# A change to a kernel

A Trainium2 kernel in raw Bass. Each change is traced through the code before it is run; then its result is given, and at the end why.

## The inputs

The reference program's inputs, by name, type and shape:

~~~text
L0_attn_x: float32 [1, 4096, 512]
L0_attn_w_qkv: float32 [1536, 512]
L0_attn_w_out: float32 [512, 512]
L0_attn_w_c1: float32 [128, 512]
L0_attn_w_c2: float32 [1, 128]
L0_ffn_w_gate: int8 [512, 2048]
L0_ffn_w_up: int8 [512, 2048]
L0_ffn_w_down: int8 [2048, 512]
L0_ffn_s_gate: float32 [2048]
L0_ffn_s_up: float32 [2048]
L0_ffn_s_down: float32 [512]
~~~

## The kernel

This version passes the check below. Parts that the changes do not touch are left out, as marked.

~~~python
from contextlib import ExitStack
import concourse.bass as bass
from concourse import mybir
F32 = mybir.dt.float32
F16 = mybir.dt.float16
BF16 = mybir.dt.bfloat16
I32 = mybir.dt.int32
ALU = mybir.AluOpType
ACT = mybir.ActivationFunctionType
AX = mybir.AxisListType
P = 128
EMB = 512
HEADS = 16
HEAD_DIM = EMB // HEADS
HALF = HEAD_DIM // 2
WINDOW = 64
REACH = WINDOW + 32
INTER = 2048
EPS = 1e-5
SCALE = float(HEAD_DIM) ** -0.5
KC = EMB // P
TILE = 512
NB = TILE // P
HG = 4
NG = HEADS // HG
STEPS = NB * NG
# ... lines 27 to 31 left out
def done(kind, instruction, steps=1):
    instruction.then_inc(kind[0], steps)
def wait(kind, eng, tile, n):
    sem, per_tile = kind
    value = tile * per_tile + (n + 1)
    if isinstance(value, int) and value <= 0:
        return
    eng.wait_ge(sem, value)
def free_view(ap, dims, offset=0):
    return bass.AP(ap.tensor, ap.offset + offset, [list(ap.ap[0])] + [list(d) for d in dims])
def build(nc, x, xT, w_qkvT, w_outT, w_gate, w_up, w_down, s_gate, s_up, s_down, rope, mask_mid, mask_first, unit,
          out):
    I8 = mybir.dt.int8
    w_gate, w_up, w_down = (w.bitcast(I8) for w in (w_gate, w_up, w_down))
    S = x.shape[0]
    NT = S // TILE
    ctx = ExitStack()
    with ctx:
        def sb(name, shape, dt):
            return ctx.enter_context(nc.sbuf_tensor(name, shape, dt))
        def sem(name):
            return ctx.enter_context(nc.semaphore(name))
        wqkv = sb("wqkv", [P, KC, 3 * EMB], F32)
        w_sums = sb("w_sums", [P, 3, KC // 2, EMB], F32)
        wout = sb("wout", [P, KC, EMB], F32)
        wg = sb("wg", [P, KC, INTER], F16)
        wu = sb("wu", [P, KC, INTER], F16)
# ... lines 59 to 82 left out
        v_own = sb("v_own", [P, NB, HEADS, 2, HEAD_DIM], F16)
        v_cross = sb("v_cross", [P, NB + 1, HEADS, 2, HEAD_DIM], F16)
        probs = sb("probs", [P, 2, HG, P], F32)
        row_sum = sb("row_sum", [P, 2, HG], F32)
        v_ratio = sb("v_ratio", [P, 2], F32)
        v_scale = sb("v_scale", [P, 2], F32)
# ... lines 89 to 93 left out
        ffn_tmp = sb("ffn_tmp", [P, 2, TILE], F32)
# ... lines 95 to 106 left out
        x_rows = qkT[:, 0:2, :, :].rearrange("p s h c -> p (s h c)").bitcast(F32).rearrange("p (b n) -> p b n", b=NB)
# ... lines 108 to 114 left out
        o_rows = v_own[:, :, :, :, :].rearrange("p b h z d -> p (b h z d)").bitcast(F32)\
# ... lines 116 to 128 left out
        rope_other = [fuse32[:, i * EMB:(i + 1) * EMB] for i in range(4)]
        wd32 = wd[:, :, :].rearrange("p s n -> p (s n)").bitcast(F32)
        first_rope_other = [wd32[:, (NB + i) * EMB:(NB + i + 1) * EMB] for i in range(4)]
        bank = [ctx.enter_context(nc.psum_tensor(f"bank{i}", [P, 512], F32)) for i in range(8)]
        bank32 = [b[:, :] for b in bank]
        S_BANKS, O_BANK = (4, 6, 5), 7
# ... lines 135 to 139 left out
        DOWN_BANKS = (5, 7)
        FIRST_PARTS = (2, 2, 1, 1)
# ... lines 142 to 147 stand in the diff
        qk_done = ev("qk_done", NB)
        first_product = ev("first_product", 2)
        second_product = ev("second_product", 2)
        fifth_product = ev("fifth_product", 2)
        sixth_product = ev("sixth_product", 2)
        seventh_product = ev("seventh_product", 2)
        scores_done = ev("scores_done", STEPS)
        pv_done = ev("pv_done", STEPS)
        gate_done = ev("gate_done", STEPS)
        up_done = ev("up_done", STEPS)
# ... lines 158 to 162 left out
        proj_done = ev("proj_done", NB)
        v_high = ev("v_high", NB)
# ... lines 165 to 172 left out
        x_summed = ev("x_summed", 8)
# ... lines 174 to 189 stand in the diff
        rope_read = ev("rope_read", NB)
        rope_done = ev("rope_done", NB)
        qk_low = ev("qk_low", NB)
        first_qk_low = sem("first_qk_low")
# ... lines 194 to 197 left out
        fuse_low = ev("fuse_low", STEPS)
        sum_inverted = ev("sum_inverted", STEPS)
        probs_ready = ev("probs_ready", STEPS)
        probs_low = ev("probs_low", STEPS)
        v_low = ev("v_low", NB)
# ... lines 203 to 206 left out
        proj_read = ev("proj_read", NB)
# ... lines 208 to 224 left out
        passed = sem("passed")
# ... lines 226 to 231 left out
        wout_in, wffn_in, const_in, sdown_in = sem("wout_in"), sem("wffn_in"), sem("const_in"), sem("sdown_in")
# ... lines 233 to 261 left out
        def wait_xT(eng, a, j):
            if isinstance(a, int) and a == 0 and j < 2:
                for k in range(KC):
                    eng.wait_ge(first_xT_in[k], 16)
            else:
                wait(xT_in[j], eng, a - 1 if j < 2 else a, 15)
        def qk_banks(j, ffn):
            even, odd = (QK_BANKS if ffn else FIRST_QK_BANKS)[j]
# ... lines 270 to 279 stand in the diff
            flat = (ffn_tmp[:, :, :].rearrange("p a n -> p (a n)"), probs[:, :, :, :].rearrange("p a h c -> p (a h c)"))[i]
            return flat.rearrange("p (s k t) -> p s k t", s=4, k=KC // 2)
# ... lines 282 to 285 left out
        def w_quarters():
            low, high = slice(0, KC // 2), slice(KC // 2, KC)
# ... lines 288 to 301 stand in the diff
        V_FIRST, V_FIFTH, V_SIXTH, V_THIRD, V_SEVENTH, V_SECOND, V_FOURTH = range(7)
# ... lines 303 to 306 left out
        def added_o(i, s):
            if i == 0:
                return wg[:, s, SWAPPED:2 * SWAPPED].bitcast(F32).rearrange("p (k t) -> p k t", k=KC // 2)
            return x1T[:, 0, :, :].rearrange("p k t -> p (k t)").bitcast(F32)\
                .rearrange("p (s k t) -> p s k t", s=4, k=KC // 2)[:, s, :, :]
# ... lines 312 to 315 left out
        def added_out(n):
# ... lines 317 to 325 stand in the diff
            return bank32[FIRST_PROJ_BANKS[j]]
# ... lines 327 to 374 left out
        def _(sp):
# ... lines 376 to 396 left out
            def first_turn_qk(j):
# ... lines 398 to 400 left out
                for part in range(FIRST_PARTS[j]):
                    for z in range(2):
                        at = (z * HEADS + part * heads) * P
                        sp.dma_start_transpose(turned_block(z, j)[:, part * heads:(part + 1) * heads, :],
                                               split_flat[j % 2][:, at:at + heads * P]).then_inc(first_qkT_in[j][part], 16)
            def first_turn_one(j, z):
# ... lines 407 to 410 left out
                sp.sem_inc(passed, 1)
# ... lines 412 to 417 stand in the diff
                                 v_own[src, j, :, :, :].rearrange("p h z d -> p (h z d)")).then_inc(v_cross_in[j][0], 16)
            def load_rows(a, j):
                if j == 0:
                    wait(scores_done, sp, a, 2 * NG - 1)
                sp.dma_start(x_rows[:, j, :], x[bass.ds(a * TILE + j * P, P), :]).then_inc(rows_in, 16)
# ... lines 423 to 514 left out
        def _(pool):
# ... lines 516 to 531 left out
            def keep_x1(a, j, ffn):
# ... lines 533 to 538 left out
                pool.sem_inc(passed, 1)
                done(x1_moved, pool.tensor_copy(x1[:, j, :], rows_place(ffn)[:, j, :]))
            def sum_first_x(i):
                sums = x_sums(i)
                front_low, front_high, back_low, back_high = x_quarters(i)
                before_it = 4 * (1 - i)
# ... lines 545 to 581 stand in the diff
                last.then_inc(w_summed, 1)
            def add_out_weights(a, f, n):
                low_left, low_right, high_left, high_right = out_quarters()
                if n == 0:
                    wait(up_done, pool, f, 3)
# ... lines 587 to 611 left out
            def reload_columns(a):
                wait(proj_done, pool, a, NB - 1)
                pool.sem_inc(passed, 1)
# ... lines 615 to 626 stand in the diff
                    last = pool.tensor_tensor(*low_operands(j, i, ffn), ALU.subtract)
# ... lines 628 to 640 left out
            def first():
# ... lines 642 to 656 left out
                for i in range(FIRST_TURNED):
# ... lines 658 to 672 stand in the diff
                for j in range(2, NB):
                    keep_x1(a, j, ffn)
            def body(t, attn, ffn, more, loads=False):
# ... lines 676 to 679 left out
                for s in range(STEPS):
                    if attn and s:
# ... lines 682 to 689 stand in the diff
                        add_front_o(a, f, s - 11)
                    if loads and s in (6, 8, 10, 12):
                        if s == 6:
                            wait(qk_low, pool, 0, NB - 1)
                            pool.sem_inc(passed, 1)
                            wait(pv_done, pool, 0, STEPS - 1)
# ... lines 696 to 701 left out
                if attn:
                    for j in range(NB):
# ... lines 704 to 711 stand in the diff
# ... lines 712 to 724 left out
        def _(pe):
            def product(dst, pairs, onto=False):
                for i, (lhsT, rhs) in enumerate(pairs):
                    last = pe.matmul(dst, lhsT, rhs, start=(i == 0 and not onto), stop=(i == len(pairs) - 1),
                                     skip_group_check=onto)
                return last
            def quarter(dst, lhsT, rhs, onto=False):
                return product(dst, [(lhsT[:, k, :], rhs[:, k, :]) for k in range(KC // 2)], onto)
# ... lines 733 to 766 left out
            def pair_second(a, i):
                front_low, front_high, back_low, back_high = x_quarters(i)
                low_even, odd_less_even, high_even, high_odd = w_quarters()
                done(second_product, quarter(pair_banks(i)[0], front_high, high_even))
# ... lines 771 to 783 stand in the diff
                done(qk_done, quarter(pair_banks(i)[1], x_sums(i)[:, 3, :, :], high_odd, True))
# ... lines 785 to 791 stand in the diff
                wait(*((proj_read, pe, a - 1, NB - 1) if i == 0 else (down_read, pe, a - 2, NB - 1)))
                pair_first(a, i)
                wait(x_summed, pe, a - 1, 7)
# ... lines 795 to 800 left out
            def values_first(a, i):
                front_low, front_high, back_low, back_high = x_quarters(i)
                low_left, right_less_left, high_left, high_right = v_quarters()
                wait(rope_read, pe, a, i)
                done(v_product[i], quarter(v_places(i)[3], front_low, low_left))
# ... lines 806 to 823 stand in the diff
                done(v_product[i], quarter(v_places(i)[0], front_high, high_left))
            def values_fourth(a, i):
# ... lines 826 to 835 stand in the diff
                values_seventh(a, 0)
                values_sixth(a, 1)
                values_second(a, 0)
                values_fourth(a, 0)
                values_third(a, 1)
                values_seventh(a, 1)
                scores(a, 0, True)
                scores(a, 1, True)
                values_second(a, 1)
                values_fourth(a, 1)
# ... lines 846 to 913 left out
            def project_o(a, j, ffn):
# ... lines 915 to 917 left out
                wait(*((rope_read, pe, a, NB - 1), (probs_ready, pe, a, STEPS - 1), (probs_ready, pe, a, STEPS - 3),
# ... lines 919 to 945 stand in the diff
                done(xmax_spread, pe.matmul(bank32[0][:, 0:P], free_view(next_max[:, :], [[0, P]]), unit_rows[:, :],
# ... lines 947 to 975 left out
            def first():
# ... lines 977 to 1027 left out
                wait(x_summed, pe, a, 3)
                pe.wait_ge(w_summed, 3)
                pair_fifth(a + 1, 1)
                pair_sixth(a + 1, 1)
# ... lines 1032 to 1037 stand in the diff
                    project_values(a)
                for s in range(STEPS):
# ... lines 1040 to 1047 left out
                    if s == 0:
                        pe.wait_ge(wffn_in, 2 * 16)
                        for half in range(2):
# ... lines 1051 to 1058 stand in the diff
                        wait(v_added, pe, a - 1, 2 * s + 1)
                    elif s == 1:
                        wait(proj_read, pe, f, 3)
# ... lines 1062 to 1083 left out
                        spread_maximum(a)
# ... lines 1085 to 1090 stand in the diff
            def copy(dst, src, scale=1.0):
                return act.activation(dst, src, ACT.Copy, scale=scale)
# ... lines 1093 to 1101 left out
            def split_high(a, j, ffn, parts=range(4)):
                wait(rope_done, act, a, j)
                if j >= 2:
                    wait_qkT(act, a, j - 2)
                for i in parts:
                    z, odd = i // 2, i % 2
                    src = free_view(rope_place(j, ffn)[2 * odd], [[HALF, HEADS], [0, 2], [1, HALF]], z * EMB // 2)
                    twice = slice(0, 2) if z == 0 else slice(0, 4, 2)
                    done(qk_high, copy(qk_split[j % 2][:, z, :, twice, odd * HALF:(odd + 1) * HALF], src))
            def keep_v(a, j, ffn):
# ... lines 1112 to 1118 stand in the diff
                wait(v_done, act, a, j)
                done(v_high, copy(v_own[:, j, :, 0, :], v_bank(j).rearrange("p (h d) -> p h d", h=HEADS),
                                  v_scale[:, 1:2]))
            def keep_value_product(a, i, dst, src, n):
                wait(v_product[i], act, a - 1, n)
                done(v_products_kept[i], copy(dst, src, v_scale[:, 1:2]))
# ... lines 1125 to 1137 stand in the diff
                copy(v_cross[0:WINDOW, 0, :, :, :].rearrange("p h z d -> p (h z d)"),
# ... lines 1139 to 1142 left out
            def keep_fifth(a, i):
                wait(fifth_product, act, a - 1, turn_of(i))
                done(products_kept, copy(kept_products(i)[1], pair_banks(i)[1]))
            def keep_sixth(a, i):
                wait(sixth_product, act, a - 1, turn_of(i))
                done(products_kept, copy(kept_products(i)[2], pair_banks(i)[2]))
# ... lines 1149 to 1165 stand in the diff
                wait(bias_done, act, a, s)
# ... lines 1167 to 1217 left out
            def body(t, attn, ffn, more):
                a, f = t, t - 1
                if attn:
                    keep_values_first(a, 0)
# ... lines 1222 to 1235 stand in the diff
                    exponentials(a, 1, ffn)
                for s in range(STEPS):
                    if attn and s >= 2 and s % 2 == 0:
                        keep_probs_high(a, s - 1, ffn)
                    if attn and s >= 2:
# ... lines 1241 to 1246 stand in the diff
                    if attn and s == 0:
# ... lines 1248 to 1250 left out
                    if s:
# ... lines 1252 to 1267 stand in the diff
                    if more and j == 2:
# ... lines 1269 to 1297 left out
        def _(dve):
# ... lines 1299 to 1349 left out
            def add_back_o(a, n):
# ... lines 1351 to 1360 left out
                else:
# ... lines 1362 to 1405 stand in the diff
                                                      in0=v_bank(j).rearrange("p (h d) -> p h d", h=HEADS),
# ... lines 1407 to 1466 left out
            def start_x1(a, j, ffn):
                wait(proj_read, dve, a, j)
                moments(ln1_chain, a, 3 * j, rows_place(ffn)[:, j, :], j % 2)
# ... lines 1470 to 1530 left out
            def sum_x(a, f):
                wait(fuse_low, dve, f, STEPS - 1)
                wait(probs_low, dve, a - 1, STEPS - 1)
# ... lines 1534 to 1551 stand in the diff
                    wait(xmax_spread, dve, a - 1, 0)
# ... lines 1553 to 1667 left out
            def front(t, more, attn=True):
# ... lines 1669 to 1688 left out
                swiglu(f, STEPS - 1)
# ... lines 1690 to 1712 stand in the diff
# ... lines 1713 to 1833 left out
    row, column = np.arange(WINDOW)[:, None], np.arange(P)[None, :]
# ... lines 1835 to 1861 left out
~~~

## The check

Each version is built for the chip and then run in the instruction-level simulator with its race detector on. The run must end, and the outputs must be finite and agree with the reference within bounds. A version can fail by a data race, a semaphore race, a deadlock, NaN or inf, wrong values, a read of memory that it has not written, or a refusal by the build. The simulator fills memory that was never written with NaN and refuses most reads of bytes that still belong to an earlier tile.

## Change 1, to the kernel above

~~~diff
--- before.py
+++ after.py
@@ -142,6 +142,7 @@
         LAST_HALVES = (slice(0, 3 * EMB // 4), slice(3 * EMB // 4, EMB))
         STORED_HALVES = (slice(0, EMB // 2), slice(EMB // 2, EMB))
         LAST_BANKS = (6, 7)
+        kept_v_weights = nc.dram_tensor("kept_v_weights", (P, NB - 1, HEADS * HEAD_DIM), F32, kind="Internal").ap()
         def ev(name, per_tile):
             return sem(name), per_tile
         v_done = ev("v_done", NB)
@@ -174,16 +175,17 @@
         v_product = [ev(f"v_product{i}", 7) for i in range(2)]
         v_products_kept = [ev(f"v_products_kept{i}", 4) for i in range(2)]
         v_added = ev("v_added", NB)
-        v_weights_added = ev("v_weights_added", 3)
+        v_weights_added = sem("v_weights_added")
+        v_weights_kept = sem("v_weights_kept")
+        v_weights_in = ev("v_weights_in", 16)
         v_weights_lessened = sem("v_weights_lessened")
         o_product = ev("o_product", 12)
-        o_products_kept = ev("o_products_kept", 8)
-        o_summed = ev("o_summed", 8)
+        o_first_kept = ev("o_first_kept", 2)
+        o_summed = ev("o_summed", 16)
         front_o_added = ev("front_o_added", 4)
         back_o_added = ev("back_o_added", 4)
         out_weights_added = ev("out_weights_added", 4)
         columns_in = ev("columns_in", 32)
-        late_columns_in = ev("late_columns_in", 32)
         w_summed = sem("w_summed")
         k_carried = ev("k_carried", 1)
         tables_scaled = ev("tables_scaled", 1)
@@ -270,10 +272,12 @@
             return bank32[even], bank32[odd]
         def pair_banks(i):
             return qk_banks(2 * i, True) + qk_banks(2 * i + 1, True)
-        def late_rows(n):
-            return wg[:, n, LATE:].bitcast(F32)
+        def v_rows(j):
+            if j == NB - 1:
+                return v_cross[:, NB, :, :, :].rearrange("p h z d -> p (h z d)").bitcast(F32)
+            return ffn_tmp[:, 0, :] if j == 1 else y[:, j // 2, :]
         def kept_products(i):
-            return rope_other if i == 0 else [late_rows(n) for n in range(KC)]
+            return rope_other if i == 0 else [o_rows[:, n, :] for n in range(NB)]
         def turn_of(i):
             return i - 1
         def x_sums(i):
@@ -288,14 +292,13 @@
             even, odd = slice(0, EMB), slice(EMB, 2 * EMB)
             return wqkv[:, low, even], wqkv[:, low, odd], wqkv[:, high, even], wqkv[:, high, odd]
         HALF_EMB = EMB // 2
-        LATE = INTER // 2
         SWAPPED = 4 * P
         def v_quarters():
             low, high = slice(0, KC // 2), slice(KC // 2, KC)
             left, right = slice(2 * EMB, 2 * EMB + HALF_EMB), slice(2 * EMB + HALF_EMB, 3 * EMB)
             return wqkv[:, low, left], wqkv[:, low, right], wqkv[:, high, left], wqkv[:, high, right]
         def added_v_weights(n):
-            return wu[:, n, LATE:].bitcast(F32).rearrange("p (k t) -> p k t", k=KC // 2)
+            return v_cross[:, 1 + n, :, :, :].rearrange("p h z d -> p (h z d)").bitcast(F32)                .rearrange("p (k t) -> p k t", k=KC // 2)
         def v_places(i):
             front, back = bank32[2 * i], bank32[2 * i + 1]
             return front[:, 0:HALF_EMB], front[:, HALF_EMB:], back[:, 0:HALF_EMB], back[:, HALF_EMB:]
@@ -317,9 +320,26 @@
             home = (wg, wu)[n // 2]
             return home[:, n % 2 * (KC // 2):(n % 2 + 1) * (KC // 2), 0:SWAPPED].bitcast(F32)
         def o_places(i):
-            outer, inner = bank32[2 * i], bank32[2 * i + 1]
-            return outer[:, 0:HALF_EMB], outer[:, HALF_EMB:], inner[:, 0:HALF_EMB], inner[:, HALF_EMB:]
-        O_FIRST, O_SEVENTH, O_SIXTH, O_FOURTH, O_FIFTH, O_THIRD = range(6)
+            return tuple(bank32[b][:, 0:HALF_EMB] for b in ((0, 1, 4, 6), (2, 3, 4, 6))[i])
+        def o_kept_products(i):
+            flat = (ffn_tmp[:, :, :].rearrange("p a n -> p (a n)"), probs[:, :, :, :].rearrange("p a h c -> p (a h c)"))
+            first, third, fourth, second = [flat[part == 3 if i == 0 else part != 3][:, at * HALF_EMB:(at + 1) * HALF_EMB]
+                                            for part, at in enumerate(((0, 1, 2, 0), (1, 2, 3, 3))[i])]
+            return first, second, third, fourth
+        def o_kept_rows(i):
+            first, second, third, fourth = o_kept_products(i)
+            return (free_view(first, [[2 * HALF_EMB, 2], [1, HALF_EMB]]), free_view(third, [[HALF_EMB, 2], [1, HALF_EMB]]))
+        SUM_BACK_RIGHT = (0, 0)
+        SUM_FRONT_LEFT = (1, 4)
+        SUM_SECOND = (2, 1)
+        SUM_THIRD = (3, 3)
+        SUM_FOURTH = (4, 2)
+        SUM_BACK = (5, 5)
+        SUM_BACK_LEFT = (6, 6)
+        SUM_FRONT = (7, 7)
+        def wait_o_sum(eng, a, i, place):
+            wait(o_summed, eng, a - 1, 8 * i + place[i])
+        O_FIRST, O_SEVENTH, O_SECOND, O_SIXTH, O_FIFTH, O_FOURTH = range(6)
         def v_bank(j):
             return bank32[FIRST_V_BANKS[j]]
         def proj_bank(j):
@@ -412,6 +432,9 @@
                 sp.dma_start_transpose(turned_block(z, j), split_flat[j % 2][:, z * HEADS * P:(z + 1) * HEADS * P])\
                     .then_inc(first_qkT_in[j][0], 16)
             def cross_v(a, j):
+                if j == 0 and not (isinstance(a, int) and a == 0):
+                    wait(v_product[1], sp, a - 1, V_FOURTH)
+                    sp.sem_inc(passed, 1)
                 wait(v_low, sp, a, j)
                 for src, dst, b in ((slice(0, WINDOW), slice(WINDOW, P), j), (slice(WINDOW, P), slice(0, WINDOW), j + 1)):
                     sp.dma_start(v_cross[dst, b, :, :, :].rearrange("p h z d -> p (h z d)"),
@@ -545,37 +568,41 @@
                 wait(probs_low, pool, 0, STEPS - 1)
                 for j in (2 * i, 2 * i + 1):
                     wait_xT(pool, 1, j)
-                pool.tensor_tensor(sums[:, 0, :, :], back_low, back_high, ALU.add).then_inc(x_summed[0], 1)
-                pool.tensor_tensor(sums[:, 2, :, :], front_low, back_low, ALU.subtract).then_inc(x_summed[0], 1)
+                pool.tensor_tensor(sums[:, 1, :, :], back_low, back_high, ALU.add).then_inc(x_summed[0], 1)
+                pool.tensor_tensor(sums[:, 0, :, :], front_low, back_low, ALU.subtract).then_inc(x_summed[0], 1)
                 pool.wait_ge(x_summed[0], before_it + 1)
-                pool.tensor_tensor(sums[:, 1, :, :], sums[:, 0, :, :], front_low, ALU.subtract).then_inc(x_summed[0], 1)
+                pool.tensor_tensor(sums[:, 2, :, :], sums[:, 1, :, :], front_low, ALU.subtract).then_inc(x_summed[0], 1)
                 pool.wait_ge(x_summed[0], before_it + 3)
-                pool.tensor_tensor(sums[:, 3, :, :], front_high, sums[:, 1, :, :], ALU.subtract).then_inc(x_summed[0], 1)
+                pool.tensor_tensor(sums[:, 3, :, :], front_high, sums[:, 2, :, :], ALU.subtract).then_inc(x_summed[0], 1)
             def lessen_v_weights():
                 low_left, low_right, high_left, high_right = v_quarters()
                 wait(v_done, pool, 0, NB - 1)
                 pool.tensor_tensor(low_right, low_right, low_left, ALU.subtract).then_inc(v_weights_lessened, 1)
-            def add_v_weights(a, f):
+            def add_v_weights():
                 low_left, right_less_left, high_left, high_right = v_quarters()
                 second, third, fourth = (added_v_weights(n) for n in range(3))
-                if isinstance(a, int) and a == 1:
-                    pool.wait_ge(v_weights_lessened, 1)
-                else:
-                    wait(up_done, pool, f, STEPS - 1)
-                done(v_weights_added, pool.tensor_tensor(second, high_right, right_less_left, ALU.subtract))
-                wait(v_weights_added, pool, a - 1, 0)
-                done(v_weights_added, pool.tensor_tensor(fourth, high_left, second, ALU.subtract))
-                done(v_weights_added, pool.tensor_tensor(third, second, low_left, ALU.subtract))
+                wait(pv_done, pool, 0, STEPS - 1)
+                pool.wait_ge(v_weights_lessened, 1)
+                pool.tensor_tensor(second, high_right, right_less_left, ALU.subtract).then_inc(v_weights_added, 1)
+                pool.wait_ge(v_weights_added, 1)
+                pool.tensor_tensor(fourth, high_left, second, ALU.subtract).then_inc(v_weights_added, 1)
+                pool.tensor_tensor(third, second, low_left, ALU.subtract).then_inc(v_weights_in[0], 16)
+            def keep_v_weights():
+                pool.wait_ge(v_weights_added, 2)
+                pool.sem_inc(passed, 1)
+                pool.wait_ge(v_weights_in[0], 16)
+                for n in range(3):
+                    pool.dma_start(kept_v_weights[:, n], added_v_weights(n)).then_inc(v_weights_kept, 16)
             def sum_w(step):
                 low_even, low_odd, high_even, high_odd = w_quarters()
                 if step == 0:
-                    last = pool.tensor_tensor(w_sums[:, 1, :, :], high_odd, low_odd, ALU.subtract)
+                    last = pool.tensor_tensor(w_sums[:, 2, :, :], high_odd, low_odd, ALU.subtract)
                 elif step == 1:
                     pool.wait_ge(w_summed, 1)
-                    last = pool.tensor_tensor(w_sums[:, 0, :, :], w_sums[:, 1, :, :], low_even, ALU.add)
+                    last = pool.tensor_tensor(w_sums[:, 1, :, :], w_sums[:, 2, :, :], low_even, ALU.add)
                 elif step == 2:
                     pool.wait_ge(w_summed, 2)
-                    last = pool.tensor_tensor(w_sums[:, 2, :, :], high_even, w_sums[:, 0, :, :], ALU.subtract)
+                    last = pool.tensor_tensor(w_sums[:, 0, :, :], high_even, w_sums[:, 1, :, :], ALU.subtract)
                 else:
                     wait(qk_done, pool, 1, 1)
                     last = pool.tensor_tensor(low_odd, low_odd, low_even, ALU.subtract)
@@ -615,12 +642,6 @@
                 for src, dst, columns in ((w_gate, wg, slice(0, 2 * SWAPPED)), (w_up, wu, slice(0, SWAPPED))):
                     done(columns_in, pool.dma_start(dst[:, :, columns],
                                                     src.rearrange("(k p) n -> p k n", p=P)[:, :, columns]), 16)
-            def reload_late_columns(a, f, attn):
-                wait(*((v_low, pool, a, NB - 1) if attn else (proj_read, pool, f, NB - 1)))
-                pool.sem_inc(passed, 1)
-                for src, dst in ((w_gate, wg), (w_up, wu)):
-                    done(late_columns_in, pool.dma_start(dst[:, :, LATE:],
-                                                         src.rearrange("(k p) n -> p k n", p=P)[:, :, LATE:]), 16)
             def split_low(a, j, ffn, parts=range(4)):
                 for i in parts:
                     wait(qk_high, pool, a, 4 * j + i)
@@ -658,15 +679,15 @@
                     pool.wait_ge(first_probsT_in[i], 16 * STEPS // FIRST_TURNED)
                 wait(pv_done, pool, a, STEPS - 5)
                 for src, dst in ((w_gate, wg), (w_up, wu)):
-                    pool.dma_start(dst[:, :, 0:LATE], src.rearrange("(k p) n -> p k n", p=P)[:, :, 0:LATE])\
-                        .then_inc(wffn_in, 16)
+                    pool.dma_start(dst[:, :, :], src.rearrange("(k p) n -> p k n", p=P)).then_inc(wffn_in, 16)
                 sum_w(3)
                 sum_first_x(0)
                 split_low(a + 1, 0, True, range(2))
                 invert_deviation1(a, 2)
                 split_low(a + 1, 0, True, range(2, 4))
                 lessen_v_weights()
-                add_v_weights(a + 1, None)
+                add_v_weights()
+                keep_v_weights()
                 for j in range(2):
                     keep_x1(a, j, ffn)
                 invert_deviation1(a, 3)
@@ -682,8 +703,6 @@
                         split_probs(a, s - 1, ffn)
                     if s:
                         split_fuse(f, s - 1)
-                    if s == 2:
-                        reload_late_columns(a, f, attn)
                     if attn and 5 <= s < 9:
                         add_out_weights(a, f, s - 5)
                     if attn and 11 <= s < 15:
@@ -704,8 +723,6 @@
                         invert_deviation1(a, j)
                         if j == 1:
                             reload_columns(a)
-                if more:
-                    add_v_weights(a + 1, f)
                 for j in range(NB):
                     i = 2 + j % 2
                     wait(ln2_chain, pool, f, 4 * j + 3)
@@ -771,13 +788,13 @@
             def pair_fifth(a, i):
                 low_even, odd_less_even, high_even, high_odd = w_quarters()
                 pe.wait_ge(w_summed, 4)
-                done(fifth_product, quarter(pair_banks(i)[1], x_sums(i)[:, 0, :, :], odd_less_even))
+                done(fifth_product, quarter(pair_banks(i)[1], x_sums(i)[:, 1, :, :], odd_less_even))
             def pair_sixth(a, i):
                 wait(products_kept, pe, a - 1, 4 * turn_of(i))
-                done(sixth_product, quarter(pair_banks(i)[2], x_sums(i)[:, 1, :, :], w_sums[:, 0, :, :], True))
+                done(sixth_product, quarter(pair_banks(i)[2], x_sums(i)[:, 2, :, :], w_sums[:, 1, :, :], True))
             def pair_seventh(a, i):
                 wait(products_kept, pe, a - 1, 4 * turn_of(i) + 2)
-                done(seventh_product, quarter(pair_banks(i)[2], x_sums(i)[:, 2, :, :], w_sums[:, 1, :, :], True))
+                done(seventh_product, quarter(pair_banks(i)[2], x_sums(i)[:, 0, :, :], w_sums[:, 2, :, :], True))
             def pair_third(a, i):
                 low_even, odd_less_even, high_even, high_odd = w_quarters()
                 wait(products_kept, pe, a - 1, 4 * turn_of(i) + 1)
@@ -785,7 +802,7 @@
             def pair_fourth(a, i):
                 front_low, front_high, back_low, back_high = x_quarters(i)
                 wait(products_kept, pe, a - 1, 4 * turn_of(i) + 3)
-                done(qk_done, quarter(pair_banks(i)[2], back_high, w_sums[:, 2, :, :], True))
+                done(qk_done, quarter(pair_banks(i)[2], back_high, w_sums[:, 0, :, :], True))
             def project_pair(a, i):
                 for j in (2 * i, 2 * i + 1):
                     wait_xT(pe, a, j)
@@ -806,18 +823,19 @@
             def values_fifth(a, i):
                 low_left, right_less_left, high_left, high_right = v_quarters()
                 wait(x_summed, pe, a - 1, 7)
-                wait(v_weights_added, pe, a - 1, 2)
-                done(v_product[i], quarter(v_places(i)[1], x_sums(i)[:, 0, :, :], right_less_left))
+                pe.wait_ge(v_weights_lessened, 1)
+                done(v_product[i], quarter(v_places(i)[1], x_sums(i)[:, 1, :, :], right_less_left))
             def values_sixth(a, i):
                 wait(v_products_kept[i], pe, a - 1, 0)
-                done(v_product[i], quarter(v_places(i)[3], x_sums(i)[:, 1, :, :], added_v_weights(0), True))
+                wait(v_weights_in, pe, a - 1, 15)
+                done(v_product[i], quarter(v_places(i)[3], x_sums(i)[:, 2, :, :], added_v_weights(0), True))
             def values_third(a, i):
                 low_left, right_less_left, high_left, high_right = v_quarters()
                 wait(v_products_kept[i], pe, a - 1, 1)
                 done(v_product[i], quarter(v_places(i)[1], x_sums(i)[:, 3, :, :], high_right, True))
             def values_seventh(a, i):
                 wait(v_products_kept[i], pe, a - 1, 2)
-                done(v_product[i], quarter(v_places(i)[3], x_sums(i)[:, 2, :, :], added_v_weights(1), True))
+                done(v_product[i], quarter(v_places(i)[3], x_sums(i)[:, 0, :, :], added_v_weights(1), True))
             def values_second(a, i):
                 front_low, front_high, back_low, back_high = x_quarters(i)
                 low_left, right_less_left, high_left, high_right = v_quarters()
@@ -826,10 +844,11 @@
                 front_low, front_high, back_low, back_high = x_quarters(i)
                 wait(v_products_kept[i], pe, a - 1, 3)
                 done(v_product[i], quarter(v_places(i)[2], back_high, added_v_weights(2)))
-            def project_values(a):
+            def begin_values(a):
                 values_first(a, 0)
                 values_fifth(a, 0)
                 values_first(a, 1)
+            def project_values(a):
                 values_sixth(a, 0)
                 values_third(a, 0)
                 values_fifth(a, 1)
@@ -919,27 +938,34 @@
                        (probs_ready, pe, a, STEPS - 2))[j])
                 done(proj_done, product(proj_bank(j), [(o_rows[:, j, k * P:(k + 1) * P], wout[:, k, :]) for k in range(KC)]))
             def project_o_pair(a, i):
-                second, chain, third, other = o_places(i)
+                front_left, front_right, back_left, back_right = o_places(i)
                 front_low, front_high, back_low, back_high = o_quarters(i)
                 low_left, low_right, high_left, high_right = out_quarters()
                 added = front_o_added if i == 0 else back_o_added
+                def quarter(dst, lhsT, rhs):
+                    return product(dst, [(lhsT[:, k, :], rhs[:, k, :]) for k in range(KC // 2)])
                 wait(fused, pe, a - 1, STEPS - 2 + i)
                 wait(o_kept, pe, a, 4 * i + 1)
-                done(o_product, quarter(chain, front_low, low_left))
+                done(o_product, quarter(front_left, front_low, low_left))
                 wait(added, pe, a - 1, 1 - i)
+                if i == 0:
+                    wait(probs_ready, pe, a, STEPS - 1)
+                else:
+                    wait_o_sum(pe, a, 0, SUM_THIRD)
                 wait(out_weights_added, pe, a - 1, 3)
-                done(o_product, quarter(other, added_o(i, 2), added_out(2)))
+                done(o_product, quarter(back_right, added_o(i, 2), added_out(2)))
+                wait(o_first_kept, pe, a - 1, i)
+                done(o_product, quarter(front_left, front_high, high_left))
                 wait(added, pe, a - 1, 2)
-                wait(o_products_kept, pe, a - 1, 4 * i)
-                done(o_product, quarter(chain, added_o(i, 1), added_out(1), True))
-                wait(o_products_kept, pe, a - 1, 4 * i + 1)
-                done(o_product, quarter(other, back_high, added_out(3), True))
-                wait(o_products_kept, pe, a - 1, 4 * i + 2)
-                done(o_product, quarter(chain, added_o(i, 0), added_out(0), True))
+                if i:
+                    wait_o_sum(pe, a, 0, SUM_BACK_LEFT)
+                done(o_product, quarter(back_left, added_o(i, 1), added_out(1)))
+                done(o_product, quarter(front_right, added_o(i, 0), added_out(0)))
+                wait_o_sum(pe, a, i, SUM_SECOND)
+                done(o_product, quarter(back_left, back_high, added_out(3)))
                 wait(added, pe, a - 1, 3)
-                done(o_product, quarter(third, added_o(i, 3), high_right))
-                wait(o_products_kept, pe, a - 1, 4 * i + 3)
-                done(proj_done, quarter(second, front_high, high_left), 2)
+                wait_o_sum(pe, a, i, SUM_FOURTH)
+                done(proj_done, quarter(front_right, added_o(i, 3), high_right), 2)
             def spread_maximum(a):
                 wait(xmax_found, pe, a - 1, 0)
                 wait(proj_read, pe, a, 1)
@@ -1032,6 +1058,7 @@
                 pair_third(a + 1, 1)
                 pair_seventh(a + 1, 1)
                 pair_fourth(a + 1, 1)
+                begin_values(a + 1)
             def body(t, attn, ffn, more):
                 a, f = t, t - 1
                 if attn:
@@ -1051,8 +1078,6 @@
                             wait_x1T(pe, f, half)
                     if s == 0:
                         wait(columns_in, pe, f - 1, 31)
-                    if s == STEPS // 2:
-                        wait(late_columns_in, pe, f, 31)
                     if s >= 2:
                         wait(gated, pe, f, s - 2)
                     elif attn:
@@ -1085,6 +1110,7 @@
                 if more:
                     for i in range(2):
                         project_pair(a + 1, i)
+                    begin_values(a + 1)
             bodies(pe, first, body)
         @block.scalar
         def _(act):
@@ -1112,7 +1138,7 @@
                 if ffn:
                     wait(proj_done, act, a - 1, j)
                     wait(v_added, act, a - 1, j)
-                    done(v_high, copy(v_own[:, j, :, 0, :], late_rows(j).rearrange("p (h d) -> p h d", h=HEADS)))
+                    done(v_high, copy(v_own[:, j, :, 0, :], v_rows(j).rearrange("p (h d) -> p h d", h=HEADS)))
                     return
                 if j == 0:
                     act.wait_ge(v_setup, V_SETUP_STEPS)
@@ -1125,13 +1151,13 @@
             def keep_values_first(a, i):
                 if i == 0:
                     wait(pair_summed, act, a - 1, 3 * turn_of(1) + 2)
-                keep_value_product(a, i, late_rows(2 * i)[:, 0:HALF_EMB], v_places(i)[3], V_FIRST)
+                keep_value_product(a, i, v_rows(2 * i)[:, 0:HALF_EMB], v_places(i)[3], V_FIRST)
             def keep_values_fifth(a, i):
-                keep_value_product(a, i, late_rows(2 * i + 1)[:, HALF_EMB:], v_places(i)[1], V_FIFTH)
+                keep_value_product(a, i, v_rows(2 * i + 1)[:, HALF_EMB:], v_places(i)[1], V_FIFTH)
             def keep_values_sixth(a, i):
-                keep_value_product(a, i, late_rows(2 * i)[:, HALF_EMB:], v_places(i)[3], V_SIXTH)
+                keep_value_product(a, i, v_rows(2 * i)[:, HALF_EMB:], v_places(i)[3], V_SIXTH)
             def keep_values_seventh(a, i):
-                keep_value_product(a, i, late_rows(2 * i + 1)[:, 0:HALF_EMB], v_places(i)[3], V_SEVENTH)
+                keep_value_product(a, i, v_rows(2 * i + 1)[:, 0:HALF_EMB], v_places(i)[3], V_SEVENTH)
             def carry_v(a):
                 wait(scale_chain, act, a - 1, 7)
                 wait_v_cross(act, a - 1, NB - 1)
@@ -1149,17 +1175,16 @@
             def keep_seventh(a, i):
                 wait(seventh_product, act, a - 1, turn_of(i))
                 done(products_kept, copy(kept_products(i)[3], pair_banks(i)[2]))
-            def keep_o_product(a, i, dst, src, n):
-                wait(o_product, act, a - 1, 6 * i + n)
-                done(o_products_kept, copy(dst, src))
+            def load_v_weights(a):
+                wait(pv_done, act, a, STEPS - 1)
+                act.sem_inc(passed, 1)
+                act.wait_ge(v_weights_kept, 3 * 16)
+                done(v_weights_in, act.dma_start(v_cross[:, 1:NB, :, :, :].rearrange("p b h z d -> p b (h z d)").bitcast(F32),
+                                                 kept_v_weights), 16)
             def keep_o_first(a, i):
-                keep_o_product(a, i, late_rows(2 * i)[:, 0:HALF_EMB], o_places(i)[1], O_FIRST)
-            def keep_o_seventh(a, i):
-                keep_o_product(a, i, late_rows(2 * i)[:, HALF_EMB:], o_places(i)[3], O_SEVENTH)
-            def keep_o_sixth(a, i):
-                keep_o_product(a, i, late_rows(2 * i + 1)[:, HALF_EMB:], o_places(i)[1], O_SIXTH)
-            def keep_o_fifth(a, i):
-                keep_o_product(a, i, late_rows(2 * i + 1)[:, 0:HALF_EMB], o_places(i)[1], O_FIFTH)
+                wait(o_product, act, a - 1, 6 * i + O_FIRST)
+                wait(*((probs_low, act, a, STEPS - 2) if i else (fuse_low, act, a - 1, STEPS - 2)))
+                done(o_first_kept, copy(o_kept_products(i)[0], o_places(i)[0]))
             def squares(dst, src, unused):
                 act.activation(unused, src, ACT.Square, accum_out=dst).then_inc(v_setup, 1)
             def exponentials(a, s, ffn):
@@ -1222,14 +1247,14 @@
                     keep_values_fifth(a, 0)
                     keep_values_first(a, 1)
                     keep_values_sixth(a, 0)
-                    split_high(a, 2, ffn)
                     keep_values_fifth(a, 1)
                     keep_values_seventh(a, 0)
                     keep_values_sixth(a, 1)
+                    split_high(a, 2, ffn)
+                    keep_values_seventh(a, 1)
                     split_high(a, 3, ffn)
                     keep_v(a, 0, ffn)
                     keep_v(a, 1, ffn)
-                    keep_values_seventh(a, 1)
                     exponentials(a, 0, ffn)
                     keep_v(a, 2, ffn)
                     keep_v(a, NB - 1, ffn)
@@ -1241,6 +1266,8 @@
                         exponentials(a, s, ffn)
                     if attn and s >= 2 and s % 2:
                         keep_probs_high(a, s - 1, ffn)
+                    if attn and s == 0:
+                        wait(v_low, act, a, 1)
                     gate_tanh(f, s)
                     if attn and s - 1 in SPLIT_AT:
                         wait_qkT(act, a, 2 + SPLIT_AT.index(s - 1))
@@ -1252,16 +1279,12 @@
                         keep_fuse_high(f, s - 1)
                 if attn:
                     keep_probs_high(a, STEPS - 1, ffn)
-                    keep_o_first(a, 0)
                 keep_fuse_high(f, STEPS - 1)
                 if attn:
-                    keep_o_seventh(a, 0)
-                    keep_o_sixth(a, 0)
-                    keep_o_fifth(a, 0)
-                    keep_o_first(a, 1)
-                    keep_o_seventh(a, 1)
-                    keep_o_sixth(a, 1)
-                    keep_o_fifth(a, 1)
+                    for i in range(2):
+                        keep_o_first(a, i)
+                    if more:
+                        load_v_weights(a)
                     for j in range(NB):
                         split_x1_high(a, j, ffn)
                 for j in range(NB):
@@ -1362,44 +1385,63 @@
                     wait(back_o_added, dve, a - 1, 2)
                     last = dve.tensor_tensor(added_o(1, 3), front_high, added_o(1, 1), ALU.subtract)
                 done(back_o_added, last)
+            def sum_o_second(a, i):
+                first, second, third, fourth = o_kept_products(i)
+                wait(o_first_kept, dve, a - 1, i)
+                wait(*((fuse_low, dve, a - 1, STEPS - 1) if i else (probs_low, dve, a, STEPS - 2)))
+                wait(o_product, dve, a - 1, 6 * i + O_SIXTH)
+                done(o_summed, dve.tensor_tensor(second, o_places(i)[2], first, ALU.add))
+            def sum_o_third(a, i):
+                first, second, third, fourth = o_kept_products(i)
+                wait_o_sum(dve, a, i, SUM_SECOND)
+                if i:
+                    wait(probs_low, dve, a, STEPS - 1)
+                done(o_summed, dve.tensor_tensor(third, o_places(i)[3], second, ALU.add))
+            def sum_o_fourth(a, i):
+                first, second, third, fourth = o_kept_products(i)
+                wait(*((probs_low, dve, a, STEPS - 1) if i else (fuse_low, dve, a - 1, STEPS - 1)))
+                wait(o_product, dve, a - 1, 6 * i + O_FIFTH)
+                wait_o_sum(dve, a, i, SUM_SECOND)
+                done(o_summed, dve.tensor_tensor(fourth, o_places(i)[1], second, ALU.add))
             def add_to_rows(rows, values):
                 return dve.scalar_tensor_tensor(out=rows, in0=values, scalar=v_scale[:, 0:1], in1=rows,
                                                 op0=ALU.mult, op1=ALU.add)
-            def outer_rows(i):
-                return free_view(x_rows[:, 2 * i, :], [[EMB + HALF_EMB, 2], [1, HALF_EMB]])
-            def inner_rows(i):
-                return free_view(x_rows[:, 2 * i, :], [[1, EMB]], HALF_EMB)
-            def in_halves(row):
-                return row.rearrange("p (z n) -> p z n", z=2)
-            def add_outer_kept(a, i):
+            def add_back_right(a, i):
                 if i == 0:
                     dve.wait_ge(rows_in, a * 16 * NB)
-                wait(o_products_kept, dve, a - 1, 4 * i + 1)
-                done(o_summed, add_to_rows(outer_rows(i), in_halves(late_rows(2 * i))))
-            def add_inner_kept(a, i):
-                wait(o_products_kept, dve, a - 1, 4 * i + 3)
-                done(o_summed, add_to_rows(inner_rows(i), late_rows(2 * i + 1)))
-            def add_outer(a, i):
+                wait(o_product, dve, a - 1, 6 * i + O_SEVENTH)
+                done(o_summed, add_to_rows(x_rows[:, 2 * i + 1, HALF_EMB:], o_places(i)[3]))
+            def add_front_left(a, i):
+                wait(o_product, dve, a - 1, 6 * i + O_SECOND)
+                done(o_summed, add_to_rows(x_rows[:, 2 * i, 0:HALF_EMB], o_places(i)[0]))
+            def add_back(a, i):
+                wait_o_sum(dve, a, i, SUM_THIRD)
+                wait_o_sum(dve, a, i, SUM_FOURTH)
+                rows = x_rows[:, 2 * i + 1, :].rearrange("p (z n) -> p z n", z=2)
+                done(o_summed, add_to_rows(rows, o_kept_rows(i)[1]))
+            def add_back_left(a, i):
+                wait(o_product, dve, a - 1, 6 * i + O_FOURTH)
+                wait_o_sum(dve, a, i, SUM_BACK)
+                done(o_summed, add_to_rows(x_rows[:, 2 * i + 1, 0:HALF_EMB], o_places(i)[2]))
+            def add_front(a, i):
+                wait_o_sum(dve, a, i, SUM_FRONT_LEFT)
+                wait_o_sum(dve, a, i, SUM_FOURTH)
+                rows = x_rows[:, 2 * i, :].rearrange("p (z n) -> p z n", z=2)
+                done(o_summed, add_to_rows(rows, o_kept_rows(i)[0]))
+            def add_front_right(a, i):
                 wait(proj_done, dve, a, 2 * i + 1)
-                wait(o_summed, dve, a - 1, 4 * i)
-                done(o_summed, add_to_rows(outer_rows(i), in_halves(bank32[2 * i])))
-            def add_inner(a, i):
-                wait(o_product, dve, a - 1, 6 * i + O_THIRD)
-                wait(o_summed, dve, a - 1, 4 * i + 1)
-                done(o_summed, add_to_rows(inner_rows(i), bank32[2 * i + 1]))
-            def proj_added(a, i):
-                wait(o_summed, dve, a - 1, 4 * i + 3)
-                dve.sem_inc(proj_read[0], 2)
+                wait_o_sum(dve, a, i, SUM_FRONT)
+                done(proj_read, add_to_rows(x_rows[:, 2 * i, HALF_EMB:], o_places(i)[1]), 2)
             def add_v(a, j):
                 i, back = j // 2, j % 2
                 wait(v_products_kept[i], dve, a - 1, 2 + back)
                 wait(v_product[i], dve, a - 1, V_FOURTH if back else V_SECOND)
-                done(v_added, dve.scalar_tensor_tensor(out=late_rows(j), in0=bank32[j], scalar=v_scale[:, 1:2],
-                                                       in1=late_rows(j), op0=ALU.mult, op1=ALU.add))
+                done(v_added, dve.scalar_tensor_tensor(out=v_rows(j), in0=bank32[j], scalar=v_scale[:, 1:2],
+                                                       in1=v_rows(j), op0=ALU.mult, op1=ALU.add))
             def split_v(a, j, ffn):
                 wait(v_high, dve, a, j)
                 if ffn:
-                    done(v_low, dve.tensor_tensor(v_own[:, j, :, 1, :], late_rows(j).rearrange("p (h d) -> p h d", h=HEADS),
+                    done(v_low, dve.tensor_tensor(v_own[:, j, :, 1, :], v_rows(j).rearrange("p (h d) -> p h d", h=HEADS),
                                                   v_own[:, j, :, 0, :], ALU.subtract))
                     return
                 done(v_low, dve.scalar_tensor_tensor(out=v_own[:, j, :, 1, :],
@@ -1534,18 +1576,18 @@
                 n = 8 * (a - 1)
                 for i in range(2):
                     front_low, front_high, back_low, back_high = x_quarters(i)
-                    done(x_summed, dve.tensor_tensor(x_sums(i)[:, 0, :, :], back_low, back_high, ALU.add))
+                    done(x_summed, dve.tensor_tensor(x_sums(i)[:, 1, :, :], back_low, back_high, ALU.add))
                 for i in range(2):
                     front_low, front_high, back_low, back_high = x_quarters(i)
                     dve.wait_ge(x_summed[0], n + i + 1)
-                    done(x_summed, dve.tensor_tensor(x_sums(i)[:, 1, :, :], x_sums(i)[:, 0, :, :], front_low, ALU.subtract))
+                    done(x_summed, dve.tensor_tensor(x_sums(i)[:, 2, :, :], x_sums(i)[:, 1, :, :], front_low, ALU.subtract))
                 for i in range(2):
                     front_low, front_high, back_low, back_high = x_quarters(i)
-                    done(x_summed, dve.tensor_tensor(x_sums(i)[:, 2, :, :], front_low, back_low, ALU.subtract))
+                    done(x_summed, dve.tensor_tensor(x_sums(i)[:, 0, :, :], front_low, back_low, ALU.subtract))
                 for i in range(2):
                     front_low, front_high, back_low, back_high = x_quarters(i)
                     dve.wait_ge(x_summed[0], n + i + 3)
-                    done(x_summed, dve.tensor_tensor(x_sums(i)[:, 3, :, :], front_high, x_sums(i)[:, 1, :, :], ALU.subtract))
+                    done(x_summed, dve.tensor_tensor(x_sums(i)[:, 3, :, :], front_high, x_sums(i)[:, 2, :, :], ALU.subtract))
             def next_scales(a, ffn):
                 big, bits = power[:, 0:1], power[:, 0:1].bitcast(I32)
                 if ffn:
@@ -1690,23 +1732,31 @@
                 if attn:
                     keep_o(a, STEPS // 2 - 2)
                     add_back_o(a, 0)
-                    add_outer_kept(a, 0)
-                    add_inner_kept(a, 0)
-                    add_inner(a, 0)
-                    add_outer(a, 0)
-                    proj_added(a, 0)
+                    add_back_right(a, 0)
+                    add_front_left(a, 0)
+                    sum_o_second(a, 0)
+                    sum_o_third(a, 0)
+                    sum_o_fourth(a, 0)
+                    add_back(a, 0)
+                    add_back_left(a, 0)
+                    add_front(a, 0)
+                    add_front_right(a, 0)
                     keep_o(a, STEPS // 2 - 1)
                     add_back_o(a, 1)
                     add_back_o(a, 2)
+                    add_back_right(a, 1)
+                    start_x1(a, 0, ffn)
+                    sum_o_second(a, 1)
                     add_back_o(a, 3)
-                    start_x1(a, 0, ffn)
-                    add_outer_kept(a, 1)
+                    sum_o_fourth(a, 1)
+                    sum_o_third(a, 1)
+                    add_front_left(a, 1)
                     start_x1(a, 1, ffn)
                     finish_x1(a, 0, ffn)
-                    add_inner_kept(a, 1)
-                    add_inner(a, 1)
-                    add_outer(a, 1)
-                    proj_added(a, 1)
+                    add_back(a, 1)
+                    add_back_left(a, 1)
+                    add_front(a, 1)
+                    add_front_right(a, 1)
                     start_x1(a, 2, ffn)
                     finish_x1(a, 1, ffn)
                     split_x1(a, 0, ffn)
~~~

### Trace

1. The diff in order.
   - New DRAM `kept_v_weights` (P, 3, 512) F32.
   - `v_weights_added` becomes a plain semaphore. `v_weights_kept`, `v_weights_in` (16 per tile) and `o_first_kept` (2) are new, `o_summed` goes 8 to 16, and `o_products_kept` and `late_columns_in` go.
   - `late_rows` becomes `v_rows` (`y`, `ffn_tmp`, `v_cross` block 4). `kept_products(1)` moves to `o_rows`, and `added_v_weights` to `v_cross` blocks 1..3.
   - `o_places` uses banks (0,1,4,6) and (2,3,4,6). Kept o products live in `ffn_tmp` and `probs`, with the `SUM_*` table.
   - `cross_v` gains a wait. `x_sums` and `w_sums` slots are permuted. Pool builds and stores the v weights once. The FFN weights load whole, and the late reload goes.
   - PE splits off `begin_values` and rewrites `project_o_pair`. Act gains `load_v_weights` and keeps one o product per pair. DVE gets the new sums.

2. Slot permutation. Back sum 0→1, back sum less front 1→2, front less back 2→0, slot 3 stays. Pool, DVE `sum_x`, `pair_fifth/sixth/seventh` and `values_*` all use the new numbers. For `w_sums` 0→1, 1→2, 2→0: `sum_w`, `pair_sixth` (1), `pair_seventh` (2) and `pair_fourth` (0) agree.

3. Does `v_rows(1) = ffn_tmp[:, 0, :]` overwrite live `x_sums(0)`? It covers slots 0 and 1. `keep_values_fifth(a, 0)` writes columns 256.., slot 1, after V_FIFTH has read it. `keep_values_seventh(a, 0)` writes slot 0 after V_SEVENTH has read it. Slots 2 and 3 are outside. Later, `gate_tanh(f, 0)` could hit the row before `split_v`; `wait(v_low, act, a, 1)` stands just before it.

4. v weights, first trip. Pool waits for `pv_done` 0/15, then writes blocks 1..3. Second adds 1 to `v_weights_added`, fourth makes it 2, and third adds 16 to `v_weights_in`. PE's `wait(v_weights_in, pe, a - 1, 15)` is 16 for a=1. Does that cover fourth? Each Q7 core runs its share of instructions in order, so third's completion on all eight cores follows fourth's. Pool also waits for 2 before its DMAs.

5. Second trip. `load_v_weights(1)` waits for all 16 `pv_done` steps, then for 48 on `v_weights_kept`, and its DMA brings `v_weights_in` to 32; PE for a=2 waits for 32. The Trainium skill advises a dedicated semaphore that is 0 at first DMA use, and here it stands at 16. The only earlier increment is complete before the DMA is issued, so the threshold is unambiguous; whether the builder objects to the mix is not printed. The load has shape (P,3,512) on both sides. The store pairs [P,512] with [P,2,256]: equal elements and equal contiguous order, though the view shapes differ.

6. `cross_v` overwrites blocks 1..4. For a≥1 its j=0 waits for `v_product[1]` at (a-1)*7+7, the last product of pair 1. Pair 0's fourth is issued earlier on PE, whose matmuls complete in order. j=3 writes half of block 4 after `v_low(a, 3)`, the last reader of `v_rows(3)`. A cycle through `scores(a, 0)` and `scores(a, 1)`? Those stand before `values_fourth(a, 1)` and need turned q and k, not `v_cross`. SP's order around it is left out.

7. `carry_v` copies part of `v_cross` to block 0 and waits for the previous tile's cross DMAs. If its source is block 4, it must precede `keep_values_fifth(a, 1)`. It is absent from the printed Act start of body; its call is in left-out lines.

8. `y[:, 0]` and `y[:, 1]` are new homes of `v_rows(0)` and `v_rows(2)`. Whether the earlier users of `y` are ordered before `keep_values_first` (which waits on `pair_summed`) is in left-out lines. This stays open.

9. `begin_values`. The old body began with `project_values(a)`, so ending the previous body with first(0), fifth(0), first(1) leaves PE order unchanged. Counts for i=0 remain first 0, fifth 1, sixth 2, third 3, seventh 4, second 5, fourth 6.

10. Kept o addresses. i=0: first `ffn_tmp` 0, third 256, fourth 512, second `probs` 0. i=1: first `probs` 256, third 512, fourth 768, second `ffn_tmp` 768. The strided views give first+fourth (step 512) and third+fourth (step 256) in both cases. Releases: slot 0 of `ffn_tmp` needs `fuse_low` 14, slot 1 needs 15, and `probs` needs `probs_low` 14 and 15. `keep_o_first`, `sum_o_second`, `sum_o_third` and `sum_o_fourth` wait for exactly these, directly or through SUM_SECOND. `sum_x`, which reuses both buffers, is not printed between `swiglu(f, STEPS - 1)` and these reads.

11. PSUM. Bank 0 is rewritten after `o_first_kept`, bank 4 after SUM_SECOND, bank 1 after SUM_FOURTH. For i=1, bank 6 waits for SUM_THIRD of i=0, which follows both its reads, and bank 4 waits for SUM_BACK_LEFT. For i=0, `probs_ready` 15 frees score banks 4 and 6. Every product opens with `start=True` and no partial group is interrupted. Each DVE operation has at most one PSUM input.

12. Counts and order. `o_product`: first 0, seventh 1, second 2, sixth 3, fifth 4, fourth 5. DVE order for i=0 is back_right 0, front_left 1, second 2, third 3, fourth 4, back 5, back_left 6, front 7. For i=1 it is back_right 0, second 1, fourth 2, third 3, front_left 4, back 5, back_left 6, front 7. Both match the `SUM_*` pairs. Arithmetic: front left = first+second product; front right = fourth sum + third product; back left = third sum + fourth product; back right = fourth sum + seventh, a consistent Winograd form.

13. Deadlock for i=1? PE's sixth needs `back_o_added` 2. DVE issues `add_back_o(a, 2)` before `sum_o_second(a, 1)`, and everything that DVE needs from PE ahead of it, PE has already issued. `add_back_o(a, 3)` precedes `sum_o_fourth`, and PE asks for it only after. Act's `keep_o_first` now follows `keep_fuse_high(f, STEPS - 1)`, so Pool's `fuse_low` can advance. Act's `split_high` moves sit behind values products that do not need turned q and k.

14. The whole FFN load replaces the half load; PE's late wait goes with the late reload. The scratch that made the reload needed (`late_rows`, `added_v_weights`) is gone from `wg` and `wu`. Any other tenant of those columns in `first` is in left-out lines.

15. Weighing. No printed line yields a fault. The riskiest new accesses are the `y` rows (a race, if an earlier user of `y` is not ordered) and block 4 against `carry_v`, neither decidable here. The riskiest that can be decided is the reuse of `ffn_tmp` under `x_sums(0)`, closed by the slot permutation and `wait(v_low, act, a, 1)`. A pass is the likelier result.

Verdict before the run: it passes the check (chance of passing: 66 in 100).

### Result

The version failed with a data race.

~~~text
RaceCondition: Single-core race (core 0)
WRITE(v_cross) without proper synchronization with prior op READ(v_cross) that updates v_weights_kept to 16, but this WRITE only waited on v_weights_kept >= 0. Both are SDMA packets (numbered per (queue, engine) ring, over the whole run, in the order their producers registered them): prior is packets on SWDGE queue 0 (qPoolDynamic) engines 0,1,2,3,4,5,6,7,8,9,10,11,12,13,14,15 (#2 on engine 0); current is packets on HWDGE queue of SP (qSPDynamicHW) engines 0,1,2,3,4,5,6,7,8,9,10,11,12,13,14,15 (#68 on engine 0): different DMA queues, and nothing but a waited semaphore orders packets across que [cut]
Prior Instruction I-901 :  PL DMACopy wait:S[v_weights_in]>=16 out=[dt.float32@kept_v_weights_set:[[1536, 128], [1, 512]]] in=[dt.float32@v_cross_set+512:[[2560, 128], [1, 512]]] queue=qPoolDynamic mode=Copy oob_is_err=True cce_op=AluOpType.bypass single_packet=False ant_dge_precooked=False  update:S[v_weights_kept]+=16
Current Instruction I-222 :  SP DMACopy out=[dt.float16@v_cross_set+1024:[[5120, 64], [1, 1024]]] in=[dt.float16@v_own_set+262144:[[4096, 64], [1, 1024]]] queue=qSPDynamicHW mode=Copy oob_is_err=True cce_op=AluOpType.bypass single_packet=False ant_dge_precooked=False  update:S[v_cross_in0]+=16
~~~

## Trying a fix

The prior READ is a Pool DMA of `keep_v_weights`: from `v_cross_set+512` in F32, block 1, into `kept_v_weights`, adding 16 to `v_weights_kept`. The current WRITE is SP's `cross_v` copy at j=0 into `v_cross_set+1024` in F16, the same block, from partition 64 of `v_own`. The message is cut after the queues. The change's new wait in `cross_v`, on `v_product[1]` at `V_FOURTH`, covers PE's reads. PE is released by `v_weights_in` 16, the same count that releases the stores, so PE can finish with stores in flight. Only `load_v_weights` waits for their completion. SP needs all three stores, 48, before its first overwrite; waiting at j=0 also covers blocks 2 and 3, since the later copies follow in SP's order, while Pool need not stall.

~~~diff
--- before.py
+++ after.py
@@ -435,4 +435,6 @@
                 if j == 0 and not (isinstance(a, int) and a == 0):
                     wait(v_product[1], sp, a - 1, V_FOURTH)
+                    sp.sem_inc(passed, 1)
+                    sp.wait_ge(v_weights_kept, 3 * 16)
                     sp.sem_inc(passed, 1)
                 wait(v_low, sp, a, j)
~~~

The three stores add 48 and nothing else raises `v_weights_kept`, so the fixed threshold holds on every later trip. Pool issues them in `first`, behind no printed wait on a later `cross_v`, so no cycle appears. The extra `passed` increment keeps the waits apart as elsewhere. The risk is a fault hidden behind this one: the new output sums, or the second trip's use of `y` and block 4. A pass remains likelier. Chance of passing: 68 in 100.

The patched version passed the check.

The run confirms that with SP held at 48 on `v_weights_kept` the race is gone and no second fault shows; the patched version was not run on a chip. The patch cures the fault. It gives up the overlap of SP's copies at j=0, which touch only blocks 0 and 1, with the stores of blocks 2 and 3. The first overwrite needs only the store of block 1, but the three stores share one semaphore, so a count below 48 does not show which of them has finished. That the wait at j=0 also covers the later copies rests on the order of the `cross_v` calls on SP, which is in left-out lines.

## Why change 1 failed

The deciding rule, stated by the message and by the Trainium skill's DMA page, is that only a waited semaphore orders DMAs on different queues. Before the change the summed v weights lay in `wu` and no DMA saved them, so `cross_v` had no such reader to wait for.

On a chip a late store could save v data as weights, which `load_v_weights` would bring back for a later tile. No chip run shows this.

The trace in hindsight. Step 6 went wrong. It asked who still reads the blocks that `cross_v` overwrites and answered with PE's products and `v_low(a, 3)`, "the last reader of `v_rows(3)`". The three stores are readers of blocks 1 to 3 as well, and they were never listed, although step 4 mentions "its DMAs". The product count (a-1)*7+7 in step 6 is right, but at a=1 it does not cover the three stores.

Step 5 found the wait for 48 on `v_weights_kept` in `load_v_weights` and tested the order of the reload alone; of the store it checked only the shape. Searching that semaphore in the failing version shows no other wait in the printed code.

Step 15's "No printed line yields a fault" is therefore false. It also names block 4 as a riskiest place, while the race is in block 1.

To carry over. When a change adds a DMA that saves a buffer, count that DMA as a reader, and check that each later writer of the buffer is ordered behind the store, as by a wait, directly or through a chain, on the store's completion semaphore, and not merely behind the semaphore that announced the data.
